# GNN edge loop: messages and scan terms moved into PSUM, scan split into two feature halves, selector and sign-count banks rearranged

A Trainium2 kernel in raw Bass, reviewed for correctness before it was run.

## The reference

~~~python
import numpy as np
import jax
import jax.numpy as jnp
def _softmax(x, axis=-1):
    return jax.nn.softmax(x, axis=axis)
def _gelu(x):
    return jax.nn.gelu(x, approximate=True)
def _silu(x):
    return jax.nn.silu(x)
def _sigmoid(x):
    return jax.nn.sigmoid(x)
def _layernorm(x, axis=-1, eps=1e-05):
    m = jnp.mean(x, axis=axis, keepdims=True)
    v = jnp.var(x, axis=axis, keepdims=True)
    return (x - m) / jnp.sqrt(v + eps)
def _scatter_add(tgt, idx, src, axis=0):
    return tgt.at[idx].add(src)
def _segment_sum(src, seg, n):
    return jax.ops.segment_sum(src, seg, n)
kernel_name = 'mk_gnn_preln_d1_gnn_r8_5e6148'
def setup_inputs(seed: int=0):
    np.random.seed(seed)
    _w = jnp.asarray
    def _rec_inputs():
        import jax
        import jax.numpy as jnp
        _gk = jax.random.key(seed)
        x = -0.0005121 + 1.001 * jax.random.normal(jax.random.fold_in(_gk, 1), (12500, 32), jnp.float32)
        src = jax.random.randint(jax.random.fold_in(_gk, 2), (400000,), 0, 12500, jnp.int32)
        dst = jax.random.randint(jax.random.fold_in(_gk, 3), (400000,), 0, 12500, jnp.int32)
        _o = jnp.argsort(dst, stable=True)
        src = src[_o]
        dst = dst[_o]
        edge_attr_16 = 0.00012405 + 0.99998 * jax.random.normal(jax.random.fold_in(_gk, 11), (400000, 16), jnp.float32)
        edge_type_8 = jax.random.randint(jax.random.fold_in(_gk, 13), (400000,), 0, 8, jnp.int32)
        node_type_4 = jax.random.randint(jax.random.fold_in(_gk, 14), (12500,), 0, 4, jnp.int32)
        return (x, src, dst, edge_attr_16, edge_type_8, node_type_4)
    x, src, dst, edge_attr_16, edge_type_8, node_type_4 = _rec_inputs()
    def _L0_gnn_setup():
        import jax, jax.numpy as jnp
        import numpy as np
        N = 12500
        E = 200000
        IN = 32
        OUT = 32
        NT = 4
        ET = 8
        ETE = 16
        ED = 16
        EAE = 16
        SLOPE = 0.2
        def _lrelu(v):
            return jnp.where(v >= 0, v, SLOPE * v)
        key = jax.random.key(seed)
        ks = jax.random.split(key, 10)
        x = jax.random.normal(ks[0], (N, IN), jnp.float32)
        edge_index = jax.random.randint(ks[1], (2, E), 0, N)
        node_type = jax.random.randint(ks[2], (N,), 0, NT)
        edge_type = jax.random.randint(ks[3], (E,), 0, ET)
        edge_attr = jax.random.normal(ks[4], (E, ED), jnp.float32)
        s = 1.0 / np.sqrt(IN)
        hetero_w = jax.random.uniform(ks[5], (NT, IN, OUT), jnp.float32, -s, s)
        hetero_b = jnp.zeros((NT, OUT), jnp.float32)
        edge_type_emb = jax.random.normal(ks[6], (ET, ETE), jnp.float32)
        edge_attr_w = jax.random.normal(ks[7], (ED, EAE), jnp.float32) / np.sqrt(ED)
        att_w = jax.random.normal(ks[8], (2 * OUT + ETE + EAE, 1), jnp.float32) * 0.1
        lin_w = jax.random.normal(ks[9], (OUT + EAE, OUT), jnp.float32) / np.sqrt(OUT + EAE)
        return dict(x=x, edge_attr=edge_attr, hetero_w=hetero_w, hetero_b=hetero_b, edge_type_emb=edge_type_emb, edge_attr_w=edge_attr_w, att_w=att_w, lin_w=lin_w, edge_index=edge_index, node_type=node_type, edge_type=edge_type)
    _L0_gnn_all = _L0_gnn_setup()
    _L0_gnn_in = {k: v for k, v in _L0_gnn_all.items() if k in ('hetero_w', 'hetero_b', 'edge_type_emb', 'edge_attr_w', 'att_w', 'lin_w')}
    del _L0_gnn_all
    return {'x': x, 'src': src, 'dst': dst, 'edge_attr_16': edge_attr_16, 'edge_type_8': edge_type_8, 'node_type_4': node_type_4, 'L0_gnn_hetero_w': _L0_gnn_in['hetero_w'], 'L0_gnn_hetero_b': _L0_gnn_in['hetero_b'], 'L0_gnn_edge_type_emb': _L0_gnn_in['edge_type_emb'], 'L0_gnn_edge_attr_w': _L0_gnn_in['edge_attr_w'], 'L0_gnn_att_w': _L0_gnn_in['att_w'], 'L0_gnn_lin_w': _L0_gnn_in['lin_w']}
def reference(x, src, dst, edge_attr_16, edge_type_8, node_type_4, L0_gnn_hetero_w, L0_gnn_hetero_b, L0_gnn_edge_type_emb, L0_gnn_edge_attr_w, L0_gnn_att_w, L0_gnn_lin_w):
    import jax
    import jax.numpy as jnp
    def _L0_gnn_ref(x, edge_attr, hetero_w, hetero_b, edge_type_emb, edge_attr_w, att_w, lin_w, edge_index, node_type, edge_type):
        import jax, jax.numpy as jnp
        import numpy as np
        N = 12500
        E = 200000
        IN = 32
        OUT = 32
        NT = 4
        ET = 8
        ETE = 16
        ED = 16
        EAE = 16
        SLOPE = 0.2
        def _lrelu(v):
            return jnp.where(v >= 0, v, SLOPE * v)
        xl = jnp.einsum('ni,nio->no', x, hetero_w[node_type]) + hetero_b[node_type]
        src, dst = (edge_index[0], edge_index[1])
        ete = _lrelu(edge_type_emb[edge_type])
        eae = _lrelu(edge_attr @ edge_attr_w)
        x_i = xl[dst]
        x_j = xl[src]
        alpha = _lrelu(jnp.concatenate([x_i, x_j, ete, eae], axis=-1) @ att_w)
        amax = jax.ops.segment_max(alpha, dst, num_segments=N)
        alpha = jnp.exp(alpha - amax[dst])
        denom = jax.ops.segment_sum(alpha, dst, num_segments=N)
        alpha = alpha / (denom[dst] + 1e-16)
        msg = jnp.concatenate([x_j, eae], axis=-1) @ lin_w * alpha
        out = jax.ops.segment_sum(msg, dst, num_segments=N)
        return out
    edge_index = jnp.stack([src, dst])
    h = jnp.maximum(_layernorm(x, axis=-1), 0.0)
    x = x + _L0_gnn_ref(h, edge_attr_16, L0_gnn_hetero_w, L0_gnn_hetero_b, L0_gnn_edge_type_emb, L0_gnn_edge_attr_w, L0_gnn_att_w, L0_gnn_lin_w, edge_index, node_type_4, edge_type_8)
    return x
_drawn_inputs = setup_inputs
def setup_inputs(seed=0):
    import zlib
    import numpy as np
    out = dict(_drawn_inputs(seed))
    spreads = {'L0_gnn_hetero_b': (0.0, 0.1)}
    factors = {'L0_gnn_edge_type_emb': 4.747}
    for name, (base, spread) in spreads.items():
        noise = np.random.default_rng([zlib.crc32(name.encode()), seed]).standard_normal(out[name].shape)
        drawn = base * np.exp(spread * noise) if base else spread * noise
        out[name] = jnp.asarray(drawn.astype(out[name].dtype))
    for name, factor in factors.items():
        out[name] = (out[name] * factor).astype(out[name].dtype)
    return out
~~~

## The kernel before

This version passed the check below.

Parts that the change does not touch are left out, as marked.

~~~python
import concourse.bass as bass
from concourse import mybir
from contextlib import ExitStack
N_NODES = 12500
N_EDGES = 400000
F_IN = 32
F_EDGE = 16
N_NODE_TYPES = 4
N_EDGE_TYPES = 8
SLOPE = 0.2
P = 128
EPP = N_EDGES // P
NPP = -(-N_NODES // P)
N_PAD = P * NPP
T = 25
CHUNKS = EPP // T
U = 5
ITERS = CHUNKS // U
TURN = T // 5
AHEAD = 2
BLOCK = 5
BPC = T // BLOCK
N_BLOCKS = N_EDGES // BLOCK
NO_ROWS = 10
DIGITS = (98, 4, 4, 8, 8)
DIGIT_AT = (0, 98, 102, 106, 114)
KD = sum(DIGITS)
LO = 128
PICK_T = 4
PICKS = -(-T // PICK_T)
PART_AT = (0, 12, 24, T)
TS = (2, 2, 2, 2, 2)
TS_BEFORE = (0, 2, 4, 6, 8)
TS_ITER = sum(TS)
TSM = max(TS)
SEL = CHUNKS * TSM
G = 5
TG = T // G
YW = F_IN + 2
NG = 7
GN = NPP // NG
VW = F_IN + 1
RW = F_IN + 3
META = 2 * T + 1
BIG = 3.0e38
OUT_OF = -float(2 ** 126)
ROUND = 12582912.0
N7 = 7
NODE_ITERS = NPP // N7
WARM_UP = 14
MB = N7 * N_NODE_TYPES
def gnn_kernel(nc, x, meta, dst_rows, dst_tmajor, type_tmajor, sel_src, row_edges, row_last, edge_attr_t, node_type,
               hetero_wT, hetero_bT, edge_type_emb, edge_attr_w, att_w, lin_w, out):
    fp32, bf16, i32 = mybir.dt.float32, mybir.dt.bfloat16, mybir.dt.int32
    ALU, ACT, AX = mybir.AluOpType, mybir.ActivationFunctionType, mybir.AxisListType
    ds = bass.ds
    table_dram = nc.dram_tensor("table_dram", (N_PAD, YW), fp32, kind="Internal").ap()
    digit_dram = nc.dram_tensor("digit_dram", (len(DIGITS), CHUNKS, T * P), bf16, kind="Internal").ap()
    score_dram = nc.dram_tensor("score_dram", (N_PAD,), fp32, kind="Internal").ap()
    sel_code_dram = nc.dram_tensor("sel_code_dram", (CHUNKS, TSM * P), mybir.dt.float16, kind="Internal").ap()
    rows_dram = nc.dram_tensor("rows_dram", (N_EDGES + N_PAD * BLOCK, RW), fp32, kind="Internal").ap()
# ... lines 62 to 66 left out
    with ctx:
        def sb(name, shape, dt=fp32):
            return ctx.enter_context(nc.sbuf_tensor(name, shape, dt))
        def sem(name):
            return ctx.enter_context(nc.semaphore(name))
# ... lines 72 to 99 left out
        table = node_buf[:, 0:NPP * YW].rearrange("p (n f) -> p n f", f=YW)
        def in_node_buf(at, shape, parts=P):
            size = shape[0] * shape[1]
            return node_buf[0:parts, at:at + size].rearrange("p (a b) -> p a b", b=shape[1])
# ... lines 104 to 133 left out
        type_i = h[:].rearrange("p n f -> p (n f)")[:, 0:EPP].bitcast(i32)
        eae_s = in_node_buf(0, [2, TG * P // 2], G * F_EDGE)
        eae = in_node_buf(TG * P, [2, TG * P // 2], G * F_EDGE)
        dstc = [sb(f"dstc{u}", [P, T + 1]) for u in range(U)]
        hic = [sb(f"hic{u}", [P, BPC]) for u in range(U)]
        loc = [sb(f"loc{u}", [P, BPC]) for u in range(U)]
        sign_hi = hi_f[:, 0:BPC * P // 2].bitcast(bf16).rearrange("p (t m) -> p t m", m=P)
        sign_lo = hi_f[:, BPC * P // 2:BPC * (P + NPP) // 2].bitcast(bf16).rearrange("p (t m) -> p t m", m=NPP)
        pen = sb("pen", [P, T])
        dscore = sb("dscore", [P, T])
        msg = in_node_buf(2 * TG * P, [T, VW])
        alpha = sb("alpha", [P, T])
        mrun = sb("mrun", [P, T + 1])
        args = sb("args", [P, 2, T])
        wts = sb("wts", [P, 2, T])
        terms = in_node_buf(2 * TG * P + T * VW, [VW, T + 1])
        keep = sb("keep", [P, VW, T + 1])
        sums = sb("sums", [P, VW, T + 1])
        sel_code = sb("sel_code", [P, SEL], mybir.dt.float16)
        sel_node = sb("sel_node", [P, SEL])
        code_sb = [dst_f[:, (NG + u) * (TSM * P // 2):(NG + u + 1) * (TSM * P // 2)].bitcast(mybir.dt.float16)
                   for u in range(U)]
        sel_onehot = dst_f[:, 0:NG * TSM * P // 2].bitcast(bf16).rearrange("p (g e) -> p g e", g=NG)
        onehot_parts = [onehot[:, 0:PART_AT[1] * P], dst_f[:, NG * TSM * P // 2 + U * TSM * P // 2:][:, 0:PART_AT[1] * P], onehot_last[:]]
        sel_mask = sb("sel_mask", [P, TSM, GN])
        sel_prod = h[:].rearrange("p n f -> p (n f)")[:, T * NPP:T * NPP + VW * GN].rearrange("p (f n) -> p f n", n=GN)
        table_group = [table[:, g * GN:(g + 1) * GN, 0:VW].rearrange("p n f -> p f n") for g in range(NG)]
        part_rest = [b[:].rearrange("p a b -> p (a b)")[:, 0:VW * GN].rearrange("p (f n) -> p f n", n=GN)
                     for b in (*rows, *hm)]
        def part_of(k, g):
            return parts[:, k, g, :].rearrange("p (f n) -> p f n", n=GN)
        last_in_buf = [(buf.rearrange("p (n j f) -> p n j f", j=BLOCK, f=RW), n) for buf, n in (
            *((b[:].bitcast(fp32)[:, 0:9 * BLOCK * RW], 9) for b in hib_sb),
# ... lines 167 to 198 left out
        next_row = sb("next_row", [P, 2])
        mg = sb("mg", [P, 8])
        merge_idx = sb("merge_idx", [P, 2], i32)
        def bank(name, n=1):
            return ctx.enter_context(nc.psum_tensor(name, [P, n, 512], fp32))
        ps_attr = bank("ps_attr", 2)
        ps_msg = bank("ps_msg", 2)
        ps_pick = bank("ps_pick", 2)
        ps_misc = bank("ps_misc", 2)
        ps_sel = ps_misc
        ps_signs = ps_msg[:, 1, 2 * G * VW:2 * G * VW + NPP]
        ps_hmT = [ps_attr, ps_pick]
        weights_in = sem("weights_in")
        zeroed = sem("zeroed")
        diag_in = sem("diag_in")
        x_in = sem("x_in")
        dst_in = sem("dst_in")
        consts = sem("consts")
        dve_step = sem("dve_step")
        signs_ready = sem("signs_ready")
        signs_mm = sem("signs_mm")
        signs_summed = sem("signs_summed")
        places_ready = sem("places_ready")
        sign_parts_ready = sem("sign_parts_ready")
# ... lines 223 to 253 left out
        sel_mm = sem("sel_mm")
        sel_read = sem("sel_read")
        gather_turns = sem("gather_turns")
        meta_in = [sem(f"meta_in{u}") for u in range(U)]
        attr_in = [sem(f"attr_in{u}") for u in range(U)]
        hib_in = [sem(f"hib_in{u}") for u in range(U)]
        gathered = [sem(f"gathered{u}") for u in range(U)]
        stored = [sem(f"stored{u}") for u in range(U)]
        attr_mm = sem("attr_mm")
        eae_scaled = sem("eae_scaled")
        eae_ready = sem("eae_ready")
        msg_mm = sem("msg_mm")
        msg_added = sem("msg_added")
        onehot_ready = sem("onehot_ready")
        pick_mm = sem("pick_mm")
        picked = sem("picked")
        args_ready = sem("args_ready")
        exp_done = sem("exp_done")
        keep_ready = sem("keep_ready")
        sums_ready = sem("sums_ready")
        rows_sums = sem("rows_sums")
        head_idx_ready = sem("head_idx_ready")
        own_in = sem("own_in")
# ... lines 277 to 310 left out
        def count(n):
            return n + 1
        def selected(i, u):
            return i * TS_ITER + TS_BEFORE[u]
        def start_at_one(eng, *sems):
# ... lines 316 to 322 left out
        def _(sp):
# ... lines 324 to 378 left out
            with sp.Fori(1, ITERS) as i:
                for u in range(U):
                    sp.wait_ge(sums_ready, count(i * U + u + 1 - U))
                    sp.dma_start(meta_sb[u][:], meta[:, ds(i * U + u, 1), :].rearrange("p a m -> p (a m)")).then_inc(
                        meta_in[u], 16)
# ... lines 384 to 481 left out
        def _(act):
# ... lines 483 to 488 left out
            nc.scalar.copy(node_w[:], ps_misc[:, 0, 0:YW])
            nc.scalar.copy(node_b[:], ps_misc[0:MB, 0, YW:2 * YW]).then_inc(node_w_sb, 1)
            act.wait_ge(var_ready, 1)
            nc.scalar.sqrt(stat[:, 3, :], stat[:, 2, :]).then_inc(dev_ready, 1)
            with act.Fori(0, NODE_ITERS // 2) as i:
                for k in range(2):
# ... lines 495 to 497 left out
                    for b, w in enumerate((4 * P, 3 * P)):
                        last = nc.scalar.copy(hmT[k][:, b * 4 * P:b * 4 * P + w], ps_hmT[k][:, b, 0:w])
                    last.then_inc(hmT_sb, 1)
            act.wait_ge(tab_sb, NODE_ITERS + 2)
            for g in range(NG):
# ... lines 503 to 506 left out
            for g in range(NG):
                act.wait_ge(rest_ready, NG + g + 1)
                last = nc.scalar.copy(part_of(2, g), part_rest[g])
            last.then_inc(parts_ready, 1)
            act.wait_ge(parts_ready, 1)
            act.wait_ge(head_counted, 1)
            act.wait_ge(table_out, 16)
            def scale_attr(c):
                act.wait_ge(attr_mm, c + 1)
                act.wait_ge(eae_ready, count(c))
                nc.scalar.mul(eae_s, ps_attr[0:G * F_EDGE, :, 0:TG * P // 2], SLOPE).then_inc(eae_scaled, 1)
            def chunk(i, u, final):
                c = i * U + u
                act.wait_ge(places_ready, c + 1)
                act.wait_ge(signs_mm, count(c))
                for t in range(BPC):
                    nc.scalar.activation(sign_hi[:, t, :], half128[:], ACT.Sign, bias=hic[u][:, t:t + 1],
                                         scale=-1.0)
                    last = nc.scalar.activation(sign_lo[:, t, :], half128[:, 0:NPP], ACT.Sign,
                                                bias=loc[u][:, t:t + 1], scale=-1.0)
                last.then_inc(signs_ready, 1)
                act.wait_ge(args_ready, c + 1)
                nc.scalar.activation(wts[:], args[:], ACT.Exp).then_inc(exp_done, 1)
                act.wait_ge(stored[u], i * 16 + 1)
                nc.scalar.copy(rows[u][:, :, VW], mrun[:, 1:T + 1])
                nc.scalar.copy(rows[u][:, :, VW + 1], dstc[u][:, 1:T + 1])
                act.wait_ge(exp_done, c + 1)
                act.wait_ge(sums_ready, count(c))
                nc.scalar.copy(keep[:, :, 1:T + 1], wts[:, 1:2, :].broadcast_to([P, VW, T])).then_inc(
                    keep_ready, 1)
                if not final:
                    scale_attr(c + 1)
                act.wait_ge(sums_ready, count(c + 1))
                nc.scalar.copy(rows[u][:, :, 0:VW], sums[:, :, 1:T + 1].rearrange("p f t -> p t f")).then_inc(
                    rows_sums, 1)
                act.wait_ge(rows_sums, count(c + 1))
                act.dma_start(rows_pm[:, ds(c * T, T), :], rows[u][:]).then_inc(stored[u], 16)
            scale_attr(0)
# ... lines 545 to 560 left out
        def _(pe):
# ... lines 562 to 571 left out
            def transposes(n, k):
                pe.wait_ge(hm_ready, n + 1)
                if not isinstance(n, int) or n:
                    pe.wait_ge(hmT_sb, n)
                    pe.wait_ge(maskT_sb, n)
                nc.tensor.transpose(ps_msg[0:MB, k, 0:P], hmask[k][:], ident[:])
                for j in range(N7):
                    last = nc.tensor.transpose(ps_hmT[k][:, j // 4, j % 4 * P:(j % 4 + 1) * P], hm[k][:, j, :],
                                               ident[:])
                last.then_inc(hmT_mm, 1)
            def products(n, k):
                pe.wait_ge(hmT_sb, count(n + 1))
                pe.wait_ge(maskT_sb, count(n + 1))
                pe.wait_ge(tab_sb, n + 1)
                nc.tensor.matmul(ps_misc[:, k, 0:N7 * YW], maskT[k][:], node_b7[:].rearrange("p a b -> p (a b)"),
                                 start=True, stop=False)
                for j in range(N7):
                    last = nc.tensor.matmul(ps_misc[:, k, j * YW:(j + 1) * YW], hmT[k][:, j * P:(j + 1) * P],
                                            node_w[:], start=False, stop=(j == N7 - 1))
                last.then_inc(tab_mm, 1)
            pe.wait_ge(zeros_ready, 1)
            pe.wait_ge(dev_ready, 1)
# ... lines 594 to 603 left out
            products(NODE_ITERS - 2, 0)
            products(NODE_ITERS - 1, 1)
            pe.wait_ge(falls_ready, 1)
            nc.tensor.matmul(ps_misc[:, 0, 0:1], before_me[:], falls[:, 0:1], start=True, stop=True).then_inc(
                falls_mm, 1)
            pe.wait_ge(s_parts, 1)
            pe.wait_ge(diag_in, 3 * G * 16)
            def select(i, u, j):
                pe.wait_ge(sel_onehot_ready if j else sel_first_ready, i * U + u + 1)
                pe.wait_ge(sel_read, count(selected(i, u) + (j - 1 if j > 1 else 0)))
                for g in range(NG):
                    for k in range(3):
                        last = nc.tensor.matmul(ps_sel[:, j % 2, 0:VW * GN], sel_onehot[:, g, j * P:(j + 1) * P],
                                                parts[:, k, g, :], start=(g == 0 and k == 0),
                                                stop=(g == NG - 1 and k == 2))
                last.then_inc(sel_mm, 1)
            def dst_scores(c, g):
                pe.wait_ge(onehot_ready, c + 1)
                pe.wait_ge(picked, count(c * PICKS + (g - 1 if g else 0)))
                for t in range(g * PICK_T, min(T, (g + 1) * PICK_T)):
                    j = t - g * PICK_T
                    k = t // PART_AT[1]
                    at = (t - PART_AT[k]) * P
                    last = nc.tensor.matmul(ps_pick[:, g % 2, j * LO:(j + 1) * LO],
                                            onehot_parts[k][0:KD, at:at + P], s_dst[0:KD, :],
                                            start=True, stop=True)
                last.then_inc(pick_mm, 1)
            def attr_product(i, u):
                pe.wait_ge(attr_in[u], (i + 1) * 16)
                for b in range(2):
                    last = nc.tensor.matmul(ps_attr[0:G * F_EDGE, b, 0:TG * P // 2], attr_w[:],
                                            attr_sb[u][:, b * (TG * P // 2):(b + 1) * (TG * P // 2)],
                                            start=True, stop=True)
                last.then_inc(attr_mm, 1)
            def chunk(i, u, final):
                c = i * U + u
                after = (i if u < U - 1 else i + 1, (u + 1) % U)
                dst_scores(c, 0)
                dst_scores(c, 1)
                if not final:
                    select(*after, 0)
                dst_scores(c, 2)
                dst_scores(c, 3)
                pe.wait_ge(eae_ready, count(c + 1))
                if not final:
                    attr_product(*after)
                pe.wait_ge(msg_added, count(c))
                pe.wait_ge(signs_summed, count(c + 1))
                eae_flat = eae.rearrange("k a b -> k (a b)")
                for g in range(TG):
                    last = nc.tensor.matmul(ps_msg[:, g // 3, g % 3 * G * VW:(g % 3 + 1) * G * VW],
                                            eae_flat[:, g * P:(g + 1) * P], msg_w[:], start=True, stop=True)
                last.then_inc(msg_mm, 1)
                for g in range(4, PICKS):
                    dst_scores(c, g)
                if not final:
                    select(*after, 1)
                pe.wait_ge(signs_ready, c + 1)
                pe.wait_ge(msg_added, count(c + 1))
                for t in range(BPC):
                    last = nc.tensor.matmul(ps_signs, sign_hi[:, t, :], sign_lo[:, t, :], start=(t == 0),
                                            stop=(t == BPC - 1))
                last.then_inc(signs_mm, 1)
            attr_product(0, 0)
            pe.wait_ge(parts_ready, 1)
            for j in range(TS[0]):
                select(0, 0, j)
            with pe.Fori(0, ITERS - 1) as i:
                for u in range(U):
                    chunk(i, u, False)
            for u in range(U):
                chunk(ITERS - 1, u, u == U - 1)
            pe.wait_ge(sign_parts_ready, 1)
            for k in range(3):
                last = nc.tensor.matmul(ps_misc[:, 1, 0:NPP], differ[:], sign_parts[:, k, :], start=(k == 0),
                                        stop=(k == 2))
            last.then_inc(differ_mm, 1)
            flag = is_unsorted(pe)
            with pe.If(flag < 1):
                pe.wait_ge(tails_in, 16)
                pe.wait_ge(head_idx_ready, 1)
                nc.tensor.transpose(ps_misc[:, 0, 0:P], mtail[:], ident[:]).then_inc(mtail_mm, 1)
                pe.wait_ge(texp_done, 1)
                nc.tensor.transpose(ps_misc[:, 0, P:2 * P], wtail[:], ident[:]).then_inc(wtailT_mm, 1)
                pe.wait_ge(wtailT_sb, 1)
                nc.tensor.matmul(ps_misc[:, 0, 2 * P:2 * P + VW], wtailT[:], tails[:, 0:VW], start=True,
                                 stop=True).then_inc(tsum_mm, 1)
            with pe.If(flag >= 1):
                with pe.Fori(0, EPP) as t:
                    pe.wait_ge(merge_keys, t + 1)
                    nc.tensor.transpose(ps_misc[:, 0, 0:P], mtail[:], ident[:])
                    nc.tensor.transpose(ps_misc[:, 0, P:2 * P], contrib[:], ident[:]).then_inc(merge_keys_mm, 1)
                    pe.wait_ge(merge_exp, t + 1)
                    nc.tensor.transpose(ps_misc[:, 1, 0:P], wtail[:], ident[:]).then_inc(merge_wT_mm, 1)
                    pe.wait_ge(merge_wT_sb, t + 1)
                    nc.tensor.matmul(ps_misc[:, 1, 2 * P:2 * P + VW], wtailT[:], tile_rows[:, 0:VW], start=True,
                                     stop=True).then_inc(merge_sum_mm, 1)
        @block.vector
        def _(dve):
            v = nc.vector
            dve.sem_inc(tab_sb, 2)
            start_at_one(dve, maskT_sb, eae_ready, signs_summed, picked, msg_added, sums_ready, sel_read)
            steps = [0]
            def done(ins, at=0):
                steps[0] += 1
                ins.then_inc(dve_step, 1)
                dve.wait_ge(dve_step, at + steps[0])
            def step(ins):
                steps[0] += 1
                ins.then_inc(dve_step, 1)
                return steps[0]
            def need(k, at):
                dve.wait_ge(dve_step, at + k)
            def stage(own_steps):
# ... lines 718 to 726 left out
            def place(n, i, u, at=0):
                if n == 0:
                    dve.wait_ge(meta_in[u], (i + 1) * 16)
                    placed[0] = step(v.tensor_copy(dstc[u][:], meta_sb[u][:, T:2 * T + 1]))
                    return
                need(placed[0], at)
                if n == 1:
                    placed[0] = step(v.tensor_scalar(hic[u][:], dst_first(u), 1.0 / NPP, 0.5 / NPP - 0.5,
                                                     ALU.mult, ALU.add))
                elif n == 2:
                    placed[0] = step(v.tensor_scalar(hic[u][:], hic[u][:], ROUND, ROUND, ALU.add, ALU.subtract))
                else:
                    v.scalar_tensor_tensor(loc[u][:], hic[u][:], -float(NPP), dst_first(u), ALU.mult,
                                           ALU.add).then_inc(places_ready, 1)
            v.memset(keep[:, :, 0:1], 0.0)
            v.memset(sums[:], 0.0).then_inc(zeros_ready, 1)
            v.memset(sign_sums[:], 0.0)
            v.memset(no_rows[:, :, 0:VW], 0.0)
            v.memset(no_rows[:, :, VW:VW + 1], -BIG)
            v.memset(no_rows[:, :, VW + 1:RW], -1.0).then_inc(node_rows_ready, 1)
            v.memset(ps_signs, 0.0)
            done(v.memset(mrun[:], 0.0))
            dve.wait_ge(weights_in, 9 * 16)
            v.tensor_copy(het_bT7[:], het_bT[:].unsqueeze(1).broadcast_to([F_IN, N7, N_NODE_TYPES])).then_inc(
                node_b7_ready, 1)
            dve.wait_ge(x_in, 32)
            sq = table[:, :, 0:F_IN]
            done(v.tensor_reduce(stat[:, 0, :], x_sb, AX.X, ALU.add))
            done(v.tensor_scalar(stat[:, 1, :], stat[:, 0, :], 1.0 / F_IN, None, ALU.mult))
            done(v.tensor_tensor(h[:], x_sb, stat[:, 1, :].unsqueeze(2).broadcast_to([P, NPP, F_IN]), ALU.subtract))
            done(v.tensor_tensor(sq, h[:], h[:], ALU.mult))
            done(v.tensor_reduce(stat[:, 0, :], sq, AX.X, ALU.add))
            v.tensor_scalar(stat[:, 2, :], stat[:, 0, :], 1.0 / F_IN, 1e-5, ALU.mult, ALU.add).then_inc(var_ready, 1)
            done(v.tensor_copy(ntype_f[:], ntype[:]))
            dve.wait_ge(consts, 12)
            done(v.tensor_tensor(tmask[:], ntype_f[:].unsqueeze(2).broadcast_to([P, NPP, N_NODE_TYPES]),
                                 types8[:, 0:N_NODE_TYPES].unsqueeze(1).broadcast_to([P, NPP, N_NODE_TYPES]),
                                 ALU.is_equal))
# ... lines 765 to 772 left out
            v.tensor_tensor(node_b7[:], node_b[:].unsqueeze(1).broadcast_to([MB, N7, YW]),
                            group_sel[:].unsqueeze(2).broadcast_to([MB, N7, YW]), ALU.mult).then_inc(node_b7_ready, 1)
            def by_type(n, k):
                v.tensor_tensor(hm[k][:].rearrange("p n (k f) -> p n k f", f=F_IN),
# ... lines 777 to 781 left out
            def from_psum(n, k):
                dve.wait_ge(hmT_mm, n + 1)
                dve.wait_ge(tab_mm, n + 1)
                v.tensor_copy(maskT[k][:], ps_msg[0:MB, k, 0:P]).then_inc(maskT_sb, 1)
            def table_rows(n, k):
                dve.wait_ge(tab_mm, n + 3)
# ... lines 788 to 893 left out
            done(v.scalar_tensor_tensor(contrib[:], rlast[:], redge[:, 0:1], contrib[:], ALU.is_equal, ALU.mult))
            def select_onehots(u, tiles, ready):
                for g in range(NG):
                    last = v.tensor_scalar(sel_onehot[:, g, tiles], code_sb[u][:, tiles], part_group[:, g:g + 1],
                                           None, ALU.is_equal)
                last.then_inc(ready, 1)
            def select_first(i, u):
                c = i * U + u
                dve.wait_ge(code_in[u], (i + 1) * 16)
                if not isinstance(c, int) or c:
                    dve.wait_ge(sel_mm, count(selected(i, u) - TS[u - 1] + 1))
                select_onehots(u, slice(0, P), sel_first_ready)
            def select_others(i, u):
                c = i * U + u
                dve.wait_ge(sel_mm, count(selected(i, u)))
                select_onehots(u, slice(P, TS[u] * P), sel_onehot_ready)
                return step(v.tensor_tensor(sel_mask[:], sel_node[:, ds(c * TSM, TSM)].unsqueeze(2).broadcast_to(
                    [P, TSM, GN]), free98[:, 0:GN].unsqueeze(1).broadcast_to([P, TSM, GN]), ALU.is_equal))
            def take_product(i, u, j):
                dve.wait_ge(sel_mm, count(selected(i, u) + j + 1))
                v.tensor_tensor(sel_prod, ps_sel[:, j % 2, 0:VW * GN].rearrange("p (f n) -> p f n", n=GN),
                                sel_mask[:, j:j + 1, :].broadcast_to([P, VW, GN]), ALU.mult).then_inc(sel_read, 1)
            def take_sum(i, u, j):
                dve.wait_ge(sel_read, count(selected(i, u) + j + 1))
                return step(v.tensor_reduce(gath[u][:, T - 1 - j, 0:VW], sel_prod, AX.X, ALU.add))
            def picks(c, g):
                dve.wait_ge(pick_mm, count(c * PICKS + g + 1))
                tiles = slice(g * PICK_T, min(T, (g + 1) * PICK_T))
                n = tiles.stop - tiles.start
                v.tensor_reduce(dscore[:, tiles], ps_pick[:, g % 2, 0:n * LO].rearrange("p (t m) -> p t m", m=LO),
                                AX.X, ALU.max).then_inc(picked, 1)
            def sum_signs(c):
                dve.wait_ge(signs_mm, count(c))
                dve.wait_ge(signs_summed, count(c))
                v.tensor_tensor(sign_sums[:], sign_sums[:], ps_signs, ALU.add).then_inc(signs_summed, 1)
            def dst_onehot(i, u):
                dve.wait_ge(hib_in[u], (i + 1) * 16 * len(DIGITS))
                for k, part_of_it in enumerate(onehot_parts):
                    tiles = slice(PART_AT[k] * P, PART_AT[k + 1] * P)
                    last = v.tensor_scalar(part_of_it[0:KD, :], hib_sb[u][0:KD, tiles], row_code[0:KD, :], None,
                                           ALU.is_equal)
                last.then_inc(onehot_ready, 1)
            def chunk(i, u, at, final):
                c = i * U + u
                after = (i if u < U - 1 else i + 1, (u + 1) % U)
                k_pen = step(v.tensor_tensor(pen[:], dstc[u][:, 1:T + 1], dstc[u][:, 0:T], ALU.is_equal))
                picks(c, 0)
                need(k_pen, at)
                step(v.tensor_scalar(pen[:], pen[:], BIG, BIG, ALU.mult, ALU.subtract))
                picks(c, 1)
                sum_signs(c)
                dve.wait_ge(eae_scaled, c + 1)
                dve.wait_ge(msg_mm, count(c))
                v.tensor_tensor(eae, eae_s, ps_attr[0:G * F_EDGE, :, 0:TG * P // 2], ALU.max).then_inc(
                    eae_ready, 1)
                if not final:
                    k_sel = select_others(*after)
                    need(k_sel, at)
                    take_product(*after, 0)
                picks(c, 2)
                if not final:
                    take_sum(*after, 0)
                    if not isinstance(i, int) or c + 2 < CHUNKS:
                        select_first(i if u < U - 2 else i + 1, (u + 2) % U)
                for g in range(3, PICKS):
                    picks(c, g)
                if not final:
                    dst_onehot(*after)
                dve.wait_ge(gathered[u], (i + 1) * (16 * (T - TS[u])))
                dve.wait_ge(msg_mm, count(c + 1))
                v.tensor_tensor(msg[:, 0:3 * G, :], gath[u][:, 0:3 * G, 0:VW],
                                ps_msg[:, 0, 0:3 * G * VW].rearrange("p (t f) -> p t f", f=VW), ALU.add)
                v.tensor_tensor(msg[:, 3 * G:T, :], gath[u][:, 3 * G:T, 0:VW],
                                ps_msg[:, 1, 0:2 * G * VW].rearrange("p (t f) -> p t f", f=VW),
                                ALU.add).then_inc(msg_added, 1)
                step(v.tensor_copy(mrun[:, 0:1], mrun[:, T:T + 1]))
                dve.wait_ge(msg_added, count(c + 1))
                dve.wait_ge(picked, count((c + 1) * PICKS))
                k = step(v.tensor_tensor(alpha[:], msg[:, :, F_IN], dscore[:], ALU.add))
                need(k, at)
                k = step(v.scalar_tensor_tensor(alpha[:], alpha[:], SLOPE, alpha[:], ALU.mult, ALU.max))
                need(k, at)
                k = step(v.tensor_tensor_scan(mrun[:, 1:T + 1], pen[:], alpha[:], mrun[:, 0:1], ALU.add, ALU.max))
                if not final:
                    place(0, *after, at)
                need(k, at)
                k = step(v.tensor_tensor(args[:, 1, :], mrun[:, 0:T], pen[:], ALU.add))
                v.tensor_tensor(args[:, 0, :], alpha[:], mrun[:, 1:T + 1], ALU.subtract)
                need(k, at)
                v.tensor_tensor(args[:, 1, :], args[:, 1, :], mrun[:, 1:T + 1], ALU.subtract).then_inc(
                    args_ready, 1)
                if not final:
                    place(1, *after, at)
                dve.wait_ge(sums_ready, count(c))
                v.tensor_copy(terms[:, :, 0:1], sums[:, :, T:T + 1])
                if not final:
                    place(2, *after, at)
                if not final:
                    place(3, *after, at)
                dve.wait_ge(exp_done, c + 1)
                v.tensor_copy(terms[:, F_IN, 1:T + 1], wts[:, 0, :])
                k = step(v.tensor_tensor(terms[:, 0:F_IN, 1:T + 1].rearrange("p f t -> p t f"), msg[:, :, 0:F_IN],
                                         wts[:, 0, :].unsqueeze(2).broadcast_to([P, T, F_IN]), ALU.mult))
                dve.wait_ge(keep_ready, c + 1)
                dve.wait_ge(rows_sums, count(c))
                need(k, at)
                v.tensor_tensor_scan(sums[:].rearrange("p f t -> p (f t)"), keep[:].rearrange("p f t -> p (f t)"),
                                     terms.rearrange("p f t -> p (f t)"), 0.0, ALU.mult,
                                     ALU.add).then_inc(sums_ready, 1)
                if not final:
                    take_product(*after, 1)
                    take_sum(*after, 1)
            dve.wait_ge(table_out, 16)
            select_first(0, 0)
            need(select_others(0, 0), 0)
            dst_onehot(0, 0)
            for j in range(TS[0]):
                take_product(0, 0, j)
                need(take_sum(0, 0, j), 0)
            select_first(0, 1)
            before = steps[0]
            STEPS = U * 12 + TS_ITER
            with dve.Fori(0, ITERS - 1) as i:
                for u in range(U):
                    chunk(i, u, i * STEPS, False)
            assert steps[0] == before + STEPS
            steps[0] = before + STEPS * (ITERS - 1)
            for u in range(U):
                chunk(ITERS - 1, u, 0, u == U - 1)
            sum_signs(CHUNKS)
            dve.wait_ge(signs_summed, count(CHUNKS + 1))
            done(v.tensor_copy(sign_parts[:, 0, :], sign_sums[:]))
            done(v.tensor_tensor(cnt[:], sign_sums[:], sign_parts[:, 0, :], ALU.subtract))
            done(v.tensor_copy(sign_parts[:, 1, :], cnt[:]))
            done(v.tensor_tensor(cnt[:], cnt[:], sign_parts[:, 1, :], ALU.subtract))
            v.tensor_copy(sign_parts[:, 2, :], cnt[:]).then_inc(sign_parts_ready, 1)
            dve.wait_ge(differ_mm, 1)
            done(v.tensor_scalar(fix[:, 0:1], ps_misc[:, 1, NPP - 1:NPP], -0.25, N_BLOCKS / 2 - 1.0, ALU.mult,
                                 ALU.add))
            done(v.scalar_tensor_tensor(fix[:, 0:1], sign_sums[:, NPP - 1:NPP], 0.5, fix[:, 0:1], ALU.mult, ALU.add))
            done(v.tensor_scalar(cnt[:], ps_misc[:, 1, 0:NPP], 0.25, fix[:, 0:1], ALU.mult, ALU.add))
            done(v.tensor_scalar(cnt[:], cnt[:], 0.0, None, ALU.max))
            done(v.tensor_scalar(scale[:, 0, :], node_id[:, 0:NPP], float(N_BLOCKS), None, ALU.add))
# ... lines 1037 to 1040 left out
            with dve.If(flag < 1):
                joined_step = stage(join_step)
                dve.wait_ge(tails_in, 16)
                v.tensor_copy(mtail[:], tails[:, VW:VW + 1].broadcast_to([P, P])).then_inc(head_idx_ready, 1)
                dve.wait_ge(mtail_mm, 1)
                joined_step(v.tensor_tensor(mtail[:], ps_misc[:, 0, 0:P], contrib[:], ALU.mult))
# ... lines 1047 to 1053 left out
                dve.wait_ge(wtailT_mm, 1)
                v.tensor_copy(wtailT[:], ps_misc[:, 0, P:2 * P]).then_inc(wtailT_sb, 1)
                v.tensor_copy(joined[:, VW:VW + 1], fix[:, 0:1])
                v.tensor_copy(joined[:, VW + 1:RW], own[:, VW + 1:RW])
# ... lines 1058 to 1060 left out
            with dve.If(flag >= 1):
# ... lines 1062 to 1064 left out
                STEPS = 14
                with dve.Fori(0, EPP) as t:
# ... lines 1067 to 1077 left out
                    v.tensor_copy(mtail[:], mg[:, 3:4].broadcast_to([P, P]))
                    v.tensor_copy(contrib[:], tile_rows[:, VW:VW + 1].broadcast_to([P, P])).then_inc(merge_keys, 1)
                    v.tensor_scalar(merge_idx[:, 0:1], tile_rows[:, VW + 1:RW], float(BLOCK), float(N_EDGES),
                                    ALU.mult, ALU.add).then_inc(merge_idx_ready, 1)
# ... lines 1082 to 1098 left out
                    dve.wait_ge(merge_wT_mm, t + 1)
                    v.tensor_copy(wtailT[:], ps_misc[:, 1, 0:P]).then_inc(merge_wT_sb, 1)
                    v.tensor_copy(joined[:, VW:VW + 1], fix[:, 0:1])
                    v.tensor_copy(joined[:, VW + 1:RW], tile_rows[:, VW + 1:RW])
# ... lines 1103 to 1125 left out
def kernel(x, src, dst, edge_attr_16, edge_type_8, node_type_4, L0_gnn_hetero_w, L0_gnn_hetero_b,
# ... lines 1127 to 1163 left out
    for name in list(arrays):
        arrays[name] = np.ascontiguousarray(arrays[name])
        args.append(nc.dram_tensor(name, arrays[name].shape, mybir.dt.from_np(arrays[name].dtype),
                                   kind="ExternalInput").ap())
    out = nc.dram_tensor("out_dram", (P, NPP, F_IN), mybir.dt.float32, kind="ExternalOutput").ap()
# ... lines 1169 to 1172 left out
~~~

## The change

The edge loop stops staging messages and scan terms in SBUF. The gathered rows are added in place onto the message product in `ps_msg`, and the weighted terms are built in one bank of `ps_misc`, 16 and then 17 features at a time so that they fit. To free that bank, both selector tiles share the other bank of `ps_misc`. The block-sign counts move into the odd bank of `ps_pick`, after its last score group has been read, so each chunk sums its own signs. A new semaphore `msg_used` tells TensorE when the messages may be overwritten.

~~~diff
--- before.py
+++ after.py
@@ -27,8 +27,9 @@
 KD = sum(DIGITS)
 LO = 128
 PICK_T = 4
 PICKS = -(-T // PICK_T)
+SIGNS_AFTER = PICKS - 2
 PART_AT = (0, 12, 24, T)
 TS = (2, 2, 2, 2, 2)
 TS_BEFORE = (0, 2, 4, 6, 8)
 TS_ITER = sum(TS)
@@ -40,8 +41,9 @@
 NG = 7
 GN = NPP // NG
 VW = F_IN + 1
 RW = F_IN + 3
+HALF = VW - F_IN // 2
 META = 2 * T + 1
 BIG = 3.0e38
 OUT_OF = -float(2 ** 126)
 ROUND = 12582912.0
@@ -140,14 +142,12 @@
         sign_hi = hi_f[:, 0:BPC * P // 2].bitcast(bf16).rearrange("p (t m) -> p t m", m=P)
         sign_lo = hi_f[:, BPC * P // 2:BPC * (P + NPP) // 2].bitcast(bf16).rearrange("p (t m) -> p t m", m=NPP)
         pen = sb("pen", [P, T])
         dscore = sb("dscore", [P, T])
-        msg = in_node_buf(2 * TG * P, [T, VW])
         alpha = sb("alpha", [P, T])
         mrun = sb("mrun", [P, T + 1])
         args = sb("args", [P, 2, T])
         wts = sb("wts", [P, 2, T])
-        terms = in_node_buf(2 * TG * P + T * VW, [VW, T + 1])
         keep = sb("keep", [P, VW, T + 1])
         sums = sb("sums", [P, VW, T + 1])
         sel_code = sb("sel_code", [P, SEL], mybir.dt.float16)
         sel_node = sb("sel_node", [P, SEL])
@@ -204,10 +204,14 @@
         ps_attr = bank("ps_attr", 2)
         ps_msg = bank("ps_msg", 2)
         ps_pick = bank("ps_pick", 2)
         ps_misc = bank("ps_misc", 2)
-        ps_sel = ps_misc
-        ps_signs = ps_msg[:, 1, 2 * G * VW:2 * G * VW + NPP]
+        ps_sel = ps_misc[:, 0, 0:VW * GN]
+        terms = ps_misc[:, 1, 0:HALF * (T + 1)].rearrange("p (f t) -> p f t", t=T + 1)
+        halves = ((0, F_IN // 2), (F_IN // 2, VW))
+        ps_signs = ps_pick[:, 1, 0:NPP]
+        msg_parts = [(ps_msg[:, b, 0:n * VW].rearrange("p (t f) -> p t f", f=VW), slice(3 * G * b, 3 * G * b + n))
+                     for b, n in enumerate((3 * G, 2 * G))]
         ps_hmT = [ps_attr, ps_pick]
         weights_in = sem("weights_in")
         zeroed = sem("zeroed")
         diag_in = sem("diag_in")
@@ -263,8 +267,9 @@
         eae_scaled = sem("eae_scaled")
         eae_ready = sem("eae_ready")
         msg_mm = sem("msg_mm")
         msg_added = sem("msg_added")
+        msg_used = sem("msg_used")
         onehot_ready = sem("onehot_ready")
         pick_mm = sem("pick_mm")
         picked = sem("picked")
         args_ready = sem("args_ready")
@@ -609,18 +614,20 @@
             pe.wait_ge(s_parts, 1)
             pe.wait_ge(diag_in, 3 * G * 16)
             def select(i, u, j):
                 pe.wait_ge(sel_onehot_ready if j else sel_first_ready, i * U + u + 1)
-                pe.wait_ge(sel_read, count(selected(i, u) + (j - 1 if j > 1 else 0)))
+                pe.wait_ge(sel_read, count(selected(i, u) + j))
                 for g in range(NG):
                     for k in range(3):
-                        last = nc.tensor.matmul(ps_sel[:, j % 2, 0:VW * GN], sel_onehot[:, g, j * P:(j + 1) * P],
+                        last = nc.tensor.matmul(ps_sel, sel_onehot[:, g, j * P:(j + 1) * P],
                                                 parts[:, k, g, :], start=(g == 0 and k == 0),
                                                 stop=(g == NG - 1 and k == 2))
                 last.then_inc(sel_mm, 1)
             def dst_scores(c, g):
                 pe.wait_ge(onehot_ready, c + 1)
                 pe.wait_ge(picked, count(c * PICKS + (g - 1 if g else 0)))
+                if g == 1:
+                    pe.wait_ge(signs_summed, count(c))
                 for t in range(g * PICK_T, min(T, (g + 1) * PICK_T)):
                     j = t - g * PICK_T
                     k = t // PART_AT[1]
                     at = (t - PART_AT[k]) * P
@@ -646,25 +653,24 @@
                 dst_scores(c, 3)
                 pe.wait_ge(eae_ready, count(c + 1))
                 if not final:
                     attr_product(*after)
-                pe.wait_ge(msg_added, count(c))
-                pe.wait_ge(signs_summed, count(c + 1))
+                pe.wait_ge(msg_used, count(2 * c))
                 eae_flat = eae.rearrange("k a b -> k (a b)")
                 for g in range(TG):
                     last = nc.tensor.matmul(ps_msg[:, g // 3, g % 3 * G * VW:(g % 3 + 1) * G * VW],
                                             eae_flat[:, g * P:(g + 1) * P], msg_w[:], start=True, stop=True)
                 last.then_inc(msg_mm, 1)
                 for g in range(4, PICKS):
                     dst_scores(c, g)
-                if not final:
-                    select(*after, 1)
                 pe.wait_ge(signs_ready, c + 1)
-                pe.wait_ge(msg_added, count(c + 1))
+                pe.wait_ge(picked, count(c * PICKS + SIGNS_AFTER + 1))
                 for t in range(BPC):
                     last = nc.tensor.matmul(ps_signs, sign_hi[:, t, :], sign_lo[:, t, :], start=(t == 0),
                                             stop=(t == BPC - 1))
                 last.then_inc(signs_mm, 1)
+                if not final:
+                    select(*after, 1)
             attr_product(0, 0)
             pe.wait_ge(parts_ready, 1)
             for j in range(TS[0]):
                 select(0, 0, j)
@@ -701,9 +707,9 @@
         @block.vector
         def _(dve):
             v = nc.vector
             dve.sem_inc(tab_sb, 2)
-            start_at_one(dve, maskT_sb, eae_ready, signs_summed, picked, msg_added, sums_ready, sel_read)
+            start_at_one(dve, maskT_sb, eae_ready, signs_summed, picked, msg_added, msg_used, sums_ready, sel_read)
             steps = [0]
             def done(ins, at=0):
                 steps[0] += 1
                 ins.then_inc(dve_step, 1)
@@ -743,9 +749,8 @@
             v.memset(sign_sums[:], 0.0)
             v.memset(no_rows[:, :, 0:VW], 0.0)
             v.memset(no_rows[:, :, VW:VW + 1], -BIG)
             v.memset(no_rows[:, :, VW + 1:RW], -1.0).then_inc(node_rows_ready, 1)
-            v.memset(ps_signs, 0.0)
             done(v.memset(mrun[:], 0.0))
             dve.wait_ge(weights_in, 9 * 16)
             v.tensor_copy(het_bT7[:], het_bT[:].unsqueeze(1).broadcast_to([F_IN, N7, N_NODE_TYPES])).then_inc(
                 node_b7_ready, 1)
@@ -910,9 +915,9 @@
                 return step(v.tensor_tensor(sel_mask[:], sel_node[:, ds(c * TSM, TSM)].unsqueeze(2).broadcast_to(
                     [P, TSM, GN]), free98[:, 0:GN].unsqueeze(1).broadcast_to([P, TSM, GN]), ALU.is_equal))
             def take_product(i, u, j):
                 dve.wait_ge(sel_mm, count(selected(i, u) + j + 1))
-                v.tensor_tensor(sel_prod, ps_sel[:, j % 2, 0:VW * GN].rearrange("p (f n) -> p f n", n=GN),
+                v.tensor_tensor(sel_prod, ps_sel.rearrange("p (f n) -> p f n", n=GN),
                                 sel_mask[:, j:j + 1, :].broadcast_to([P, VW, GN]), ALU.mult).then_inc(sel_read, 1)
             def take_sum(i, u, j):
                 dve.wait_ge(sel_read, count(selected(i, u) + j + 1))
                 return step(v.tensor_reduce(gath[u][:, T - 1 - j, 0:VW], sel_prod, AX.X, ALU.add))
@@ -922,9 +927,9 @@
                 n = tiles.stop - tiles.start
                 v.tensor_reduce(dscore[:, tiles], ps_pick[:, g % 2, 0:n * LO].rearrange("p (t m) -> p t m", m=LO),
                                 AX.X, ALU.max).then_inc(picked, 1)
             def sum_signs(c):
-                dve.wait_ge(signs_mm, count(c))
+                dve.wait_ge(signs_mm, count(c + 1))
                 dve.wait_ge(signs_summed, count(c))
                 v.tensor_tensor(sign_sums[:], sign_sums[:], ps_signs, ALU.add).then_inc(signs_summed, 1)
             def dst_onehot(i, u):
                 dve.wait_ge(hib_in[u], (i + 1) * 16 * len(DIGITS))
@@ -940,9 +945,8 @@
                 picks(c, 0)
                 need(k_pen, at)
                 step(v.tensor_scalar(pen[:], pen[:], BIG, BIG, ALU.mult, ALU.subtract))
                 picks(c, 1)
-                sum_signs(c)
                 dve.wait_ge(eae_scaled, c + 1)
                 dve.wait_ge(msg_mm, count(c))
                 v.tensor_tensor(eae, eae_s, ps_attr[0:G * F_EDGE, :, 0:TG * P // 2], ALU.max).then_inc(
                     eae_ready, 1)
@@ -960,17 +964,17 @@
                 if not final:
                     dst_onehot(*after)
                 dve.wait_ge(gathered[u], (i + 1) * (16 * (T - TS[u])))
                 dve.wait_ge(msg_mm, count(c + 1))
-                v.tensor_tensor(msg[:, 0:3 * G, :], gath[u][:, 0:3 * G, 0:VW],
-                                ps_msg[:, 0, 0:3 * G * VW].rearrange("p (t f) -> p t f", f=VW), ALU.add)
-                v.tensor_tensor(msg[:, 3 * G:T, :], gath[u][:, 3 * G:T, 0:VW],
-                                ps_msg[:, 1, 0:2 * G * VW].rearrange("p (t f) -> p t f", f=VW),
-                                ALU.add).then_inc(msg_added, 1)
+                for part_of_it, tiles in msg_parts:
+                    last = v.tensor_tensor(part_of_it, gath[u][:, tiles, 0:VW], part_of_it, ALU.add)
+                last.then_inc(msg_added, 1)
                 step(v.tensor_copy(mrun[:, 0:1], mrun[:, T:T + 1]))
                 dve.wait_ge(msg_added, count(c + 1))
                 dve.wait_ge(picked, count((c + 1) * PICKS))
-                k = step(v.tensor_tensor(alpha[:], msg[:, :, F_IN], dscore[:], ALU.add))
+                for part_of_it, tiles in msg_parts:
+                    last = v.tensor_tensor(alpha[:, tiles], part_of_it[:, :, F_IN], dscore[:, tiles], ALU.add)
+                k = step(last)
                 need(k, at)
                 k = step(v.scalar_tensor_tensor(alpha[:], alpha[:], SLOPE, alpha[:], ALU.mult, ALU.max))
                 need(k, at)
                 k = step(v.tensor_tensor_scan(mrun[:, 1:T + 1], pen[:], alpha[:], mrun[:, 0:1], ALU.add, ALU.max))
@@ -983,24 +987,36 @@
                 v.tensor_tensor(args[:, 1, :], args[:, 1, :], mrun[:, 1:T + 1], ALU.subtract).then_inc(
                     args_ready, 1)
                 if not final:
                     place(1, *after, at)
+                sum_signs(c)
                 dve.wait_ge(sums_ready, count(c))
-                v.tensor_copy(terms[:, :, 0:1], sums[:, :, T:T + 1])
                 if not final:
                     place(2, *after, at)
-                if not final:
                     place(3, *after, at)
-                dve.wait_ge(exp_done, c + 1)
-                v.tensor_copy(terms[:, F_IN, 1:T + 1], wts[:, 0, :])
-                k = step(v.tensor_tensor(terms[:, 0:F_IN, 1:T + 1].rearrange("p f t -> p t f"), msg[:, :, 0:F_IN],
-                                         wts[:, 0, :].unsqueeze(2).broadcast_to([P, T, F_IN]), ALU.mult))
-                dve.wait_ge(keep_ready, c + 1)
-                dve.wait_ge(rows_sums, count(c))
-                need(k, at)
-                v.tensor_tensor_scan(sums[:].rearrange("p f t -> p (f t)"), keep[:].rearrange("p f t -> p (f t)"),
-                                     terms.rearrange("p f t -> p (f t)"), 0.0, ALU.mult,
-                                     ALU.add).then_inc(sums_ready, 1)
+                for n, (f0, f1) in enumerate(halves):
+                    fn = min(f1, F_IN)
+                    v.tensor_copy(terms[:, 0:f1 - f0, 0:1], sums[:, f0:f1, T:T + 1])
+                    if n == 0:
+                        dve.wait_ge(exp_done, c + 1)
+                    else:
+                        v.tensor_copy(terms[:, F_IN - f0, 1:T + 1], wts[:, 0, :])
+                    for part_of_it, tiles in msg_parts:
+                        last = v.tensor_tensor(
+                            terms[:, 0:fn - f0, 1 + tiles.start:1 + tiles.stop].rearrange("p f t -> p t f"),
+                            part_of_it[:, :, f0:fn], wts[:, 0, tiles].unsqueeze(2).broadcast_to(
+                                [P, tiles.stop - tiles.start, fn - f0]), ALU.mult)
+                    last.then_inc(msg_used, 1)
+                    if n == 0:
+                        dve.wait_ge(keep_ready, c + 1)
+                        dve.wait_ge(rows_sums, count(c))
+                    dve.wait_ge(msg_used, count(2 * c + n + 1))
+                    last = v.tensor_tensor_scan(sums[:, f0:f1, :].rearrange("p f t -> p (f t)"),
+                                                keep[:, f0:f1, :].rearrange("p f t -> p (f t)"),
+                                                terms[:, 0:f1 - f0, :].rearrange("p f t -> p (f t)"), 0.0, ALU.mult, ALU.add)
+                    if n == 0:
+                        need(step(last), at)
+                last.then_inc(sums_ready, 1)
                 if not final:
                     take_product(*after, 1)
                     take_sum(*after, 1)
             dve.wait_ge(table_out, 16)
@@ -1019,10 +1035,9 @@
             assert steps[0] == before + STEPS
             steps[0] = before + STEPS * (ITERS - 1)
             for u in range(U):
                 chunk(ITERS - 1, u, 0, u == U - 1)
-            sum_signs(CHUNKS)
-            dve.wait_ge(signs_summed, count(CHUNKS + 1))
+            dve.wait_ge(signs_summed, count(CHUNKS))
             done(v.tensor_copy(sign_parts[:, 0, :], sign_sums[:]))
             done(v.tensor_tensor(cnt[:], sign_sums[:], sign_parts[:, 0, :], ALU.subtract))
             done(v.tensor_copy(sign_parts[:, 1, :], cnt[:]))
             done(v.tensor_tensor(cnt[:], cnt[:], sign_parts[:, 1, :], ALU.subtract))
~~~

## The check

The check is the build for the chip, then a run in the instruction-level simulator with its race detector on. The run must end, and the outputs must be finite and agree with the reference within bounds. The ways it can end:

A. it passes
B. a data race: two accesses to the same memory (SBUF, PSUM or DRAM) that nothing orders, a PSUM bank conflict among them
C. a semaphore race: a wait that different increments can meet, or an increment or clear that is not ordered with a wait and can change what the wait sees
D. deadlock or hang: instructions wait on each other for ever, whether the build finds the cycle, the simulator stops, or the run times out
E. NaN or inf turns up in an output or on the way
F. wrong values: finite, but they differ from the reference by more than the check allows
G. a read of memory that was never written or still holds another tile's data, or an access out of bounds
H. the build refuses the kernel: no space, an operand or instruction that the hardware rules do not allow, or a check of the builder such as low-precision accumulation
I. the chip stops the program with an error

## The review, before the run

Constants used: T=25, VW=33, GN=14, PICKS=7, U=5, CHUNKS=125, HALF=17, two selector tiles per chunk. `count(n)` is n+1, for semaphores that start at one.

**`ps_pick` bank 1 (least trusted).** It now holds score groups 1, 3, 5 and `ps_signs`.
- The sign matmuls wait for `picked` at `count(c * PICKS + SIGNS_AFTER + 1)` = 7c+7. That means picks 0 to 5 are done, so group 5 has been read. Group 6 and its pick use bank 0.
- `dst_scores(c, 1)` waits for `signs_summed >= count(c)`, so chunk c-1's signs have been read before group 1 overwrites them.
- Groups 3 and 5 wait for picks 1 and 3 through `g - 1`. No other matmul enters the bank during the five-matmul sign accumulation.

**Sign counts.** `sum_signs(c)` waits for `signs_mm` at `count(c + 1)`, so nothing stale is read at c=0 and the removed memset is not needed. There are 125 sums from a start of one, which gives 126 = `count(CHUNKS)`, the final wait.

**`ps_misc`.**
- Bank 0 holds `ps_sel`, 462 columns. `select` waits for `sel_read` at `count(2c' + j)`, where c' is the selected chunk. Every earlier product has therefore been read, tile 0 before tile 1 included.
- The prologue alternates correctly: `take_product(0, 0, 0)` releases `select(0, 0, 1)`.
- Bank 1 holds `terms`, 17*26 = 442 columns, used only by VectorE in the loop. The setup products there were read under `tab_mm`. The later `differ` matmul waits for `sign_parts_ready`.

**`ps_msg`.**
- TensorE writes after `msg_used >= count(2 * c)`, when both halves of chunk c-1 are consumed. VectorE starts after `msg_mm`.
- `msg_parts` gives 15 tiles (495 columns) and 10 tiles (330), matching `g // 3` and `g % 3 * G * VW`.
- The alpha reads wait for `msg_added`. The last multiply of each half carries the increment, and VectorE finishes in order.

**Halves.**
- Features 0..15 use 16 rows. Features 16..31 plus the denominator in row `F_IN - f0` = 16 use 17 rows. Column 0 and columns 1..25 are all written.
- `need(step(last), at)` holds the second half's writes until the first scan has read `terms`. The next chunk's writes wait for `sums_ready`.
- The second half reads `sums[:, 16:33, T]`, which the first scan has not touched. `keep` column 0 is zero, so each feature restarts from its carry.
- `sums_ready` comes only from the second scan, so ScalarE's writes to `keep` and reads of `sums` stay ordered. `rows_sums` protects `sums` from an early overwrite.

**Operand rules.** The Trainium skill's PSUM page says a VectorE instruction given two PSUM tensors reads the second as zeros. Every new instruction with two tensor inputs has one: `gath` with `part_of_it`, `part_of_it` with `dscore` or `wts`, `keep` with `terms`. All these PSUM writes are fp32.

**Steps.** The multiply's step is gone and the first scan adds one, so 12 per chunk remain. With two `take_sum` steps that is 14*5 = 70 = `STEPS`, so the assertion holds.

**Deadlock.**
- `sum_signs(c)` needs TensorE's signs, which need ScalarE's `signs_ready` and picks 0 to 5. The picks come earlier in the same VectorE chunk.
- ScalarE's signs need `places_ready` from chunk c-1 and the end of its own chunk c-1.
- `select(*after, 1)`, now after the signs, needs only the one-hots and product 0 from earlier in the chunk.
- TensorE's next-chunk group 1 needs `sum_signs(c)`, which precedes the VectorE wait for selector tile 1. That tile is issued before the next chunk. No cycle found.

**Other checks.** `msg_added` still rises once per chunk after the last `gath` read, so waits on it elsewhere keep their meaning. The expressions and the order of summation are unchanged. `2 * c` puts an integer on the left of a loop expression, unlike the visible older code; that is a small build risk, as is a scan operand in PSUM.

Chances: A 90, B 3, C 1, D 2, E 0.5, F 1, G 0.5, H 2, I 0.
Forecast: A

## The result

The version passed the check. It also gave the right result on a Trainium2 chip.

## Which parts matter

Each of these was run through the same check:

- the change without its part at lines 613 to 662 (from `pe.wait_ge(sel_read, count(selected(i, u) + (j - 1 if j > 1 else 0)))`) of the kernel before: was refused by the build ("IndexError: too many indices for AP: access pattern is 2-dimensional, but 3 were indexed /   line 1185, in kernel: gnn_kernel(nc, *args, out) /   line 565, in gnn_kernel: @block.tensor")
- the change without its part at lines 914 to 944 (from `v.tensor_tensor(sel_prod, ps_sel[:, j % 2, 0:VW * GN].rearrange("p (f `) of the kernel before: was refused by the build ("IndexError: too many indices for AP: access pattern is 2-dimensional, but 3 were indexed /   line 1185, in kernel: gnn_kernel(nc, *args, out) /   line 707, in gnn_kernel: @block.vector")

## Why

The build, the race detector and the comparison all passed, and a Trainium2 chip gave the right result. The orderings below are read from the code, and no slip named here was run.

**`ps_pick` bank 1.** Score groups 1, 3 and 5 share it with `ps_signs`. TensorE starts the signs after `pe.wait_ge(picked, count(c * PICKS + SIGNS_AFTER + 1))`, which is 7c+7 on a semaphore that starts at one, so picks 0 to 5 of chunk c are done.

One less would prove only picks 0 to 4. Group 6 asks for no more than that, so the first sign matmul could overwrite group 5 unread.

In the other direction, `if g == 1:` adds `pe.wait_ge(signs_summed, count(c))`. Without it, group 1 of chunk c needs only the picks and one-hots that VectorE finishes before `sum_signs(c - 1)` in the previous chunk. It could overwrite that chunk's signs before they are summed.

**Signs summed in their own chunk.** `sum_signs` now waits for `count(c + 1)`. The first sum therefore follows the first sign group, and the deleted memset of `ps_signs` is not missed. The 125 sums end at 126, which is the final `count(CHUNKS)`.

**`ps_misc` bank 0.** Both selector tiles use the same 462 columns. `pe.wait_ge(sel_read, count(selected(i, u) + j))` makes tile 1 wait for the read of tile 0.

With the older expression, tile 1 would not wait for that read. Inside the loop, the sign wait on pick 5 would still cover it, because VectorE takes tile 0's product before that pick. In the prologue nothing would: `select(0, 0, 1)` needs only one-hots that are ready before `take_product(0, 0, 0)`.

**`ps_misc` bank 1.** `terms` needs 16*26 = 416 columns and then 17*26 = 442, within 512. `need(step(last), at)` keeps the second half from overwriting terms that the first scan still reads. `dve.wait_ge(msg_used, count(2 * c + n + 1))` puts each scan after its multiplies.

Splitting the scan leaves the values alone. Column 0 of `keep` is zero, so every feature restarts from its own carry, and the first scan never touches `sums[:, 16:33, T]`.

**`ps_msg`.** TensorE waits for `count(2 * c)`, matching two increments per chunk. This wait has slack. The `eae_ready` wait just above it already needs VectorE to be in chunk c, past its own wait for both halves of chunk c-1. A count that was too low here might have gone unseen; `count(2 * c + 1)` would instead have waited for chunk c's own multiplies, which need this product.

**Wait cycles.** In VectorE's code, picks 0 to 6 precede `sum_signs(c)`, which precedes `take_product(*after, 1)`. In TensorE's code, the message product, groups 4 to 6, the signs and `select(*after, 1)` follow in that order. Each wait points to something earlier in the other stream. ScalarE's signs need `places_ready` and sums from chunk c-1.

**Step count.** The multiply lost its step and the first scan gained one: 12 per chunk and two `take_sum` steps make 14, and 14*5 = 70 meets the assertion.

**What the evidence leaves open.** Both runs with a part left out stopped on the same indexing error, because `ps_sel` is now two-dimensional. They show that the writer's and the reader's indexing must each change with the definition of `ps_sel`. They say nothing about the waits in those ranges. The initial `places_ready` increment lies in lines left out.

## On a chip

By the Trainium skill's PSUM page, two engines in one bank and partition quadrant at once raise an error whatever columns they use, so the bank sharing here needs its orderings to hold at real timings. The printed edge loop supplies those orderings, and the chip run reported above gave the right result, but the number of chip runs is not shown.

## The review in hindsight

The forecast was right. The deciding step was the two-way check of `ps_pick` bank 1: "picks 0 to 5 are done, so group 5 has been read", together with the `signs_summed` wait ahead of group 1. The walk over the new position of `select(*after, 1)` closed the deadlock question in the same way.

The build accepted both points that the review left as risks, `2 * c` and a PSUM operand of the scan.

One point can be added. The review rightly gives `msg_used` as what holds TensorE off `ps_msg`, but `pe.wait_ge(eae_ready, count(c + 1))` just above already implies it, since VectorE waits on `msg_used` itself before it reaches that increment. The conclusion is unaffected.

## What to carry to other kernels

When a buffer moves into a PSUM bank that already has users, list every user of the bank in each engine's code order and prove both directions: the last old read before the new write, and the new read before the next old write. When two slots become one, recheck the wait of the second tile in the prologue as well as in the loop. A run that fails on an index error after a part is removed shows that shapes belong together, and proves nothing about the waits in that part.
